# A change to a kernel

A Trainium2 kernel in raw Bass. Each change is traced through the code before it is run; then its result is given, and at the end why.

## The inputs

From the reference program:

~~~python
kernel_name = 'mk_gnn_resnorm_d1_gnn_r32_ecaa13'
_drawn_inputs = setup_inputs
def setup_inputs(seed: int=0):
    np.random.seed(seed)
    _w = jnp.asarray
    def _rec_inputs():
        import jax
        import jax.numpy as jnp
        _gk = jax.random.key(seed)
        x = -7.329e-05 + 0.9999 * jax.random.normal(jax.random.fold_in(_gk, 1), (50000, 512), jnp.float32)
        _s = jax.random.randint(jax.random.fold_in(_gk, 2), (12500,), 0, 50000, jnp.int32)
        _d = jax.random.randint(jax.random.fold_in(_gk, 3), (12500,), 0, 50000, jnp.int32)
        _loop = jnp.arange(50000, dtype=jnp.int32)
        src = jnp.concatenate([_s, _d, _loop])
        dst = jnp.concatenate([_d, _s, _loop])
        _o = jnp.argsort(dst, stable=True)
        src = src[_o]
        dst = dst[_o]
        return (x, src, dst)
    x, src, dst = _rec_inputs()
    def _L0_gnn_setup():
        import jax, jax.numpy as jnp
        import numpy as np
        N = 3125
        E = 25000
        D_IN = 512
        D_OUT = 512
        EPS = 1e-05
        key = jax.random.key(seed)
        k = jax.random.split(key, 7)
        x = jax.random.normal(k[0], (N, D_IN), dtype=jnp.float32)
        edge_index = jax.random.randint(k[1], (2, E), 0, N, dtype=jnp.int64)
        W_l = jax.random.normal(k[2], (D_OUT, D_IN), dtype=jnp.float32) * 0.02
        b_l = jnp.zeros((D_OUT,), dtype=jnp.float32)
        W_r = jax.random.normal(k[3], (D_OUT, D_IN), dtype=jnp.float32) * 0.02
        gamma = jnp.ones((D_OUT,), dtype=jnp.float32)
        beta = jnp.zeros((D_OUT,), dtype=jnp.float32)
        return {'x': x, 'edge_index': edge_index, 'W_l': W_l, 'b_l': b_l, 'W_r': W_r, 'gamma': gamma, 'beta': beta}
    _L0_gnn_all = _L0_gnn_setup()
    _L0_gnn_in = {k: v for k, v in _L0_gnn_all.items() if k in ('W_l', 'b_l', 'W_r', 'gamma', 'beta')}
    del _L0_gnn_all
    return {'x': x, 'src': src, 'dst': dst, 'L0_gnn_W_l': _L0_gnn_in['W_l'], 'L0_gnn_b_l': _L0_gnn_in['b_l'], 'L0_gnn_W_r': _L0_gnn_in['W_r'], 'L0_gnn_gamma': _L0_gnn_in['gamma'], 'L0_gnn_beta': _L0_gnn_in['beta']}
def setup_inputs(seed=0):
    import zlib
    import numpy as np
    out = dict(_drawn_inputs(seed))
    spreads = {'L0_gnn_b_l': (0.0, 0.1), 'L0_gnn_gamma': (1.0, 0.2), 'L0_gnn_beta': (0.0, 0.1)}
    factors = {}
    for name, (base, spread) in spreads.items():
        noise = np.random.default_rng([zlib.crc32(name.encode()), seed]).standard_normal(out[name].shape)
        drawn = base * np.exp(spread * noise) if base else spread * noise
        out[name] = jnp.asarray(drawn.astype(out[name].dtype))
    for name, factor in factors.items():
        out[name] = (out[name] * factor).astype(out[name].dtype)
    return out
~~~

## The kernel

This version passes the check below. Parts that the changes do not touch are left out, as marked.

~~~python
from contextlib import ExitStack
import concourse.bass as bass
from concourse import mybir
ALU = mybir.AluOpType
ACT = mybir.ActivationFunctionType
AX = mybir.AxisListType
F32 = mybir.dt.float32
F32R = mybir.dt.float32r
BF16 = mybir.dt.bfloat16
I32 = mybir.dt.int32
U32 = mybir.dt.uint32
P = 128
TG = 5
GR = TG * P
PW = 2 * P
WIN = 10
# ... lines 17 to 21 left out
BEHIND = 1
# ... lines 23 to 26 left out
NB2 = 9
# ... lines 28 to 31 left out
):
    N, D = x.shape
    E = src.shape[0]
    KC = D // P
    G = N // GR
    LAST = N - G * GR
    U = G
    TILES = -(-N // P)
    LAST_ROWS = N - (TILES - 1) * P
    EB = largest_divisor(E, P)
    NB = E // EB
    BP = largest_divisor(NB, P)
    BC = NB // BP
    HALF = WIN // 2 * U
# ... lines 46 to 50 left out
    h_dram = nc.dram_tensor("h_scratch", (N + 2 * P, D), F32).ap()
    def rows_in(g):
        return LAST if isinstance(g, int) and g == G else P
    def tiles_in(g):
        return 1 if isinstance(g, int) and g == G else TG
    def group_of(t, g):
        if isinstance(g, int) and g == G:
            return t[G * GR:N, :]
        return t[bass.ds(g * GR, GR), :].rearrange("(p t) f -> p t f", t=TG)
    def part_of(tile, g):
        return tile[0:LAST, 0, :] if isinstance(g, int) and g == G else tile
    def stored(g):
        return 8 * (g - g % 2) + 16
    with ExitStack() as ctx:
        def sem(name):
            return ctx.enter_context(nc.semaphore(name))
        def allocator(stack, side="left"):
            return lambda name, shape, dt: stack.enter_context(nc.sbuf_tensor(name, shape, dt, side=side))
# ... lines 69 to 72 left out
        ones_ff = sb("ones_ff", [P, P], F32)
# ... lines 74 to 81 left out
        scale_b = sb("scale_b", [P, D], F32)
        vec_b = sb("vec_b", [P, 3, D], F32)
# ... lines 84 to 91 left out
        wc = {part: s1(f"wc_{part}", [P, KC, D], F32R) for part in ("hi", "lo")}
        wl = {part: s1(f"wl_{part}", [P, KC, D], F32R) for part in ("hi", "lo")}
# ... lines 94 to 108 left out
        w_raw = s0("w_raw", [P, 2, KC, D], F32)
# ... lines 110 to 116 left out
        before = s0("before", [BP, BC, U], BF16)
# ... lines 118 to 145 left out
        acc1 = sr("acc1", [P, TG, D], F32)
        acc2 = sr("acc2", [P, TG, D], F32)
        hs = sr("hs", [P, 2, TG, D], F32)
# ... lines 149 to 160 left out
        earlier = sg("earlier", [P, P], F32)
# ... lines 162 to 167 left out
        xn = sr("xn", [P, 2, D], F32)
        xf = sr("xf", [P, 2, 2, D], F32)
        xe = sr("xe", [P, D], F32)
        xe_hi = sr("xe_hi", [P, D], F32R)
        xe_lo = sr("xe_lo", [P, D], F32R)
        dd = sr("dd", [P, 2, D], F32)
        zz = sr("zz", [P, 2, D], F32)
# ... lines 175 to 181 left out
        hx = s2("hx", [P, NB2, 2, TG, D], F32)
        hb = [hx[:, i, 0] for i in range(NB2)]
        xb = [hx[:, i, 1] for i in range(NB2)]
        bn = [hb[NB2 - 1][:, i, :] for i in range(5)]
        sum2 = s2("sum2", [P, 4, 8], F32)
        ssq2 = s2("ssq2", [P, 4, 8], F32)
        nm2 = s2("nm2", [P, 4, 8], F32)
        sd2 = s2("sd2", [P, 4, 8], F32)
        rs2 = s2("rs2", [P, 4, 8], F32)
        nr2 = s2("nr2", [P, 4, 8], F32)
# ... lines 192 to 198 stand in the diff
        s_wc, s_wch, s_wcl, s_wlh, s_wll = (sem(n) for n in ("wc_summed", "wc_hi", "wc_lo", "wl_hi", "wl_lo"))
        s_pv, s_gv = sem("vector_step"), sem("general_vector_step")
        s_tot, s_base, s_before, s_first, s_pick = (sem(n) for n in (
            "blocks_counted", "blocks_summed", "blocks_before", "first_blocks", "picks_ready"))
        s_cast, s_parts, s_win, s_got = (sem(n) for n in ("parts_cast", "parts_ready", "windows_picked", "windows_copied"))
        s_slot0, s_rank, s_member, s_xrank = (sem(n) for n in (
            "slots_marked", "slots_ranked", "extras_marked", "extras_ranked"))
        s_cov, s_covs, s_flag, s_clear = (sem(n) for n in (
            "edges_covered", "cover_summed", "left_over_ready", "sums_cleared"))
        s_xt = [sem(f"xT_loaded{b}") for b in range(2)]
        s_xh, s_xlp, s_xld = sem("x_hi_ready"), sem("x_lo_by_pool"), sem("x_lo_by_vector")
        s_dm, s_ev = sem("h_summed"), sem("h_copied")
        s_st = [sem(f"h_stored{b}") for b in range(2)]
        s_hot, s_slot, s_ct, s_idx, s_wgt = (sem(n) for n in (
            "one_hots_built", "slots_filled", "slots_copied", "indices_ready", "weights_ready"))
        s_is = sem("index_steps")
        s_gn = [sem(f"rows_gathered{h}") for h in range(2)]
        s_gf = [sem(f"neighbours_gathered{h}") for h in range(2)]
        s_ge = sem("extras_gathered")
        s_go = sem("gather_allowed")
        s_t, s_xeh, s_xel, s_spread = (sem(n) for n in (
            "differences_begun", "extras_hi", "extras_lo", "spread_ready"))
        s_e, s_d, s_x, s_dh, s_dl, s_z, s_ze = (sem(n) for n in (
            "extras_spread", "differences_ready", "differences_transposed", "dT_hi_ready", "dT_lo_ready",
            "z_summed", "z_copied"))
        s_sc = [sem(f"z_added{h}") for h in range(2)]
        s_sl = [sem(f"h_loaded{b}") for b in range(2)]
        s_a1, s_sq, s_a2 = sem("sums_taken"), sem("squares_ready"), sem("squares_taken")
        s_fz, s_fzd = sem("dump_cleared"), sem("dump_set")
        s_zero, s_zf, s_blk, s_sle, s_eq, s_er, s_sg, s_ss, s_sp, s_sa, s_scg = (sem(n) for n in (
            "zeros_ready", "general_sums_cleared", "block_free", "edges_loaded", "same_row_steps", "repeats_found",
            "sources_gathered", "sums_gathered", "block_summed", "sums_added", "sums_scattered"))
        s_ml, s_mc, s_mm, s_ms, s_mnext = (sem(n) for n in (
            "sums_loaded", "mean_steps", "means_ready", "means_stored", "means_written"))
        s_c = [sem(f"general_{n}") for n in ("loaded", "difference", "transposed", "hi", "lo", "product", "added",
                                             "stored", "squared", "taken")]
# ... lines 235 to 245 stand in the diff
        def turns():
            return range(-EARLY, G + LAG + 1)
        later = [(g, t) for g in range(FRONT, G + 1) for t in range(tiles_in(g))]
        def tiles_by(u):
# ... lines 250 to 254 left out
        def lows(u, places):
            return lambda place: [g + 1 for i, (later_by, at) in enumerate(places) if at == place
                                  for n, (g, t) in enumerate(tiles_at(u - later_by)) if n == i and t == 2 and g < G]
        def pair_at(u):
# ... lines 259 to 264 stand in the diff
                b = g % 2 if isinstance(g, int) else None
                sp.dma_start(raw[:, b, :, 0:LAST] if g == G else raw[:, b],
                             xT_part if g == G else xT_whole[g]).then_inc(s_xt[b], 16)
            for s, w, m in ((s_wl_in, wT_l, 0), (s_wr_in, wT_r, 1)):
# ... lines 269 to 281 left out
            with nc.allow_non_contiguous_dma(reason="three short vectors, to each partition"):
                for m, v in enumerate((b_l, gamma, beta)):
                    sp.dma_start(vec_b[:, m], v.rearrange("(o f) -> o f", o=1).to_broadcast([P, D])).then_inc(s_vec, 16)
            sp.wait_ge(s_fz, 1)
            for h in range(2):
                sp.dma_start(h_dram[N + h * P:N + h * P + P, :], scale_b[:]).then_inc(s_fzd, 16)
            def after_group(g, b):
# ... lines 289 to 294 left out
                sp.wait_ge(s_ev, TG * g + tiles_in(g))
                sp.dma_start(group_of(h_dram, g), part_of(h_out[:, b], g)).then_inc(s_st[b], 16)
            for g in range(FRONT):
                after_group(g, g % 2)
            def load_sums(g):
                b = g % 2
                sp.wait_ge(s_st[b], stored(g))
                last = min(g + BEHIND, U - 1)
                for h in range(2):
                    sp.wait_ge(s_sc[h], 16 * (last + 1))
                if g >= 2:
                    sp.wait_ge(s_a2, g - 1)
                sp.dma_start(part_of(hs[:, b], g), group_of(h_dram, g)).then_inc(s_sl[b], 16)
            def load2_h(k):
# ... lines 309 to 315 stand in the diff
            def load_early():
                sp.wait_ge(s_dm, TG * G + 1)
                sp.wait_ge(s_ev, TG * G + 1)
                sp.wait_ge(s_st[0], stored(G))
# ... lines 320 to 324 left out
            with sp.If(sp.value_load(left_over[0:1, 0:1], min_val=0, max_val=1) > 0):
# ... lines 326 to 333 left out
                sp.dma_start(sum_dram[N - LAST_ROWS:N, :], e_sum[0:LAST_ROWS, :]).then_inc(s_zf, 16)
                sp.wait_ge(s_zf, 16 * TILES)
                sp.sem_inc(s_blk, 1)
                with sp.Fori(0, NB) as n:
# ... lines 338 to 342 left out
                    sp.dma_start(e_row[0:EB, 0:EB], dst.bitcast(U32)[bass.ds(n * EB, EB)]
                                 .rearrange("(o p) -> o p", o=1).to_broadcast([EB, EB])).then_inc(s_sle, 16)
                sp.wait_ge(s_blk, NB + 1)
                def mean_tile(d, n):
# ... lines 347 to 349 left out
                    sp.dma_start(mean_dram[rows, :], e_x[0:n, 0:D]).then_inc(s_ms, 16)
# ... lines 351 to 358 left out
                def correct(g):
                    sp.dma_start(part_of(hs[:, 0], g), group_of(mean_dram, g)).then_inc(s_c[0], 16)
                    sp.dma_start(part_of(hs[:, 1], g), group_of(x, g)).then_inc(s_c[0], 16)
                    sp.dma_start(part_of(h_out[:, 0], g), group_of(h_dram, g)).then_inc(s_c[0], 16)
                    sp.wait_ge(s_c[6], TG * g + tiles_in(g))
                    sp.dma_start(group_of(h_dram, g), part_of(h_out[:, 0], g)).then_inc(s_c[7], 16)
# ... lines 365 to 372 left out
            with sp.Else():
                for u in turns():
                    for g, t in tiles_at(u):
                        if t == tiles_in(g) - 1:
# ... lines 377 to 381 left out
            sp.wait_ge(s_done, 1)
            for k in range(KEPT, NB2 - 1):
                load2_h(k)
                load2_x(k)
            sp.wait_ge(s_bnr, 1)
            load2_h(NB2 - 1)
# ... lines 388 to 395 stand in the diff
                    load2_x(k + NB2)
# ... lines 397 to 403 stand in the diff
                n, i = rows_in(g), (b + t) % 2
                cols = slice(t * P, t * P + n)
                if t == 0:
                    if isinstance(g, int) and g <= FRONT:
# ... lines 408 to 413 left out
                for kc in range(KC):
# ... lines 415 to 418 left out
                    pe.matmul(pd[i][0:n, :], hi, wc["hi"][:, kc, :], start=kc == 0, stop=False)
                    pe.matmul(pd[i][0:n, :], hi, wc["lo"][:, kc, :], start=False, stop=False)
                    last = pe.matmul(pd[i][0:n, :], lo, wc["hi"][:, kc, :], start=False, stop=kc == KC - 1)
                last.then_inc(s_dm, 1)
            def sum_blocks():
                pe.wait_ge(s_const, 2)
                pe.wait_ge(s_tot, 1)
                pe.matmul(psl[0:BP, 0:BC], tri[0:BP, 0:BP], tot_b[:], start=True, stop=False)
                for s in range(1, BC):
                    last = pe.matmul(psl[0:BP, s:BC], ones_b[0:BP, 0:BP], tot_b[:, 0:BC - s], start=False, stop=s == BC - 1)
                last.then_inc(s_base, 1)
            def find_first():
                pe.wait_ge(s_before, 1)
                for c in range(BC):
                    last = pe.matmul(p6[:, 0:U], ones_b[0:BP, :], before[:, c, :], start=c == 0, stop=c == BC - 1)
                last.then_inc(s_first, 1)
            def pick_windows(a):
# ... lines 436 to 442 left out
                for j in range(2):
                    for c in range(BC):
                        last = pe.matmul(banks[a % 3][j][0:EB, 0:HALF], part_b[:, a, c, :],
                                         pick[:, c, j * WIN // 2:(j + 1) * WIN // 2, :].rearrange("p w u -> p (w u)"),
                                         start=c == 0, stop=c == BC - 1)
                    last.then_inc(s_win, 1)
            def half(t, j):
                return t[0:EB, j * WIN // 2:(j + 1) * WIN // 2, :].rearrange("p w u -> p (w u)")
            def rank_slots():
                pe.wait_ge(s_slot0, 1)
                pe.wait_ge(s_got, 14)
                for j in range(2):
                    last = pe.matmul(banks[0][j][0:EB, 0:HALF], tri[0:EB, 0:EB], half(b2["slot"], j), start=True, stop=True)
                last.then_inc(s_rank, 1)
            def rank_extras():
                pe.wait_ge(s_member, 1)
                for j in range(2):
                    pe.matmul(banks[1][j][0:EB, 0:HALF], tri[0:EB, 0:EB], half(b2["member"], j), start=True, stop=False)
                    last = pe.matmul(banks[1][j][0:EB, 0:HALF], ones_b[0:EB, 0:EB], half(b2["sofar"], j),
                                     start=False, stop=True)
                last.then_inc(s_xrank, 1)
            def sum_cover():
                pe.wait_ge(s_cov, 1)
                pe.matmul(p6[0:1, 0:1], cov[0:EB, 0:1], ones_ff[0:EB, 0:1], start=True, stop=False)
                pe.matmul(p6[0:1, 0:1], qs[0:BP, :], ones_ff[0:BP, 0:1], start=False, stop=True).then_inc(s_covs, 1)
# ... lines 468 to 482 left out
            def fill_slots(u):
                pe.wait_ge(s_hot, u + 1)
                pe.wait_ge(s_ct, u + 1)
                for h in range(2):
                    for i in range(HW[h]):
                        pe.matmul(psl[:, 8 * h:8 * h + 6], hot[0:EB, HW[0] * h + i, :], vals[0:EB, i + H1 * h, u, :],
                                  start=i == 0, stop=i == HW[h] - 1)
                for w in range(WIN):
                    last = pe.matmul(psl[:, 16:20], hotx[0:EB, w, :], valsx[0:EB, w, u, :], start=w == 0, stop=w == WIN - 1)
                last.then_inc(s_slot, 1)
            def spread_extras(u, h):
# ... lines 494 to 499 left out
                pe.matmul(pe_[:], to, xe_hi[:], start=True, stop=False)
                pe.matmul(pe_[:], to, xe_lo[:], start=False, stop=True).then_inc(s_e, 1)
            def transpose_difference(u, h):
# ... lines 503 to 505 left out
                for kc in range(KC):
                    last = pe.transpose(px[:, kc * P:(kc + 1) * P], dd[:, h, kc * P:(kc + 1) * P], ident[:])
                last.then_inc(s_x, 1)
            def times_wl(out_bank, n):
                for kc in range(KC):
# ... lines 511 to 513 left out
                    last = pe.matmul(out_bank[0:n, :], lo, wl["hi"][:, kc, :], start=False, stop=kc == KC - 1)
                return last
            def correction(u, h):
                if 2 * u + h == 0:
                    pe.wait_ge(s_wll, KC)
                pe.wait_ge(s_dl, 2 * u + h + 1)
# ... lines 520 to 525 stand in the diff
                    for b in range(2):
                        for t in range(TG):
                            product(2 * q + (FRONT + b), b, t)
                product(G, G % 2, 0)
                with pe.Fori(0, NB) as n:
                    pe.wait_ge(s_eq, 3 * n + 2)
                    pe.wait_ge(s_sg, 16 * n + 16)
                    pe.matmul(pe_[0:EB, :], same[0:EB, 0:EB], e_x[0:EB, 0:D], start=True, stop=True)
                    pe.matmul(psl[0:EB, 0:CW - D], same[0:EB, 0:EB], e_x[0:EB, D:CW], start=True,
                              stop=True).then_inc(s_sp, 1)
                def correct(g, t):
                    n = rows_in(g)
# ... lines 538 to 541 left out
                    for kc in range(KC):
                        last = pe.transpose(px[:, kc * P:kc * P + n], hs[0:n, 0, t, kc * P:(kc + 1) * P], ident[0:n, 0:n])
                    last.then_inc(s_c[2], 1)
                    pe.wait_ge(s_c[4], TG * g + t + 1)
                    if t > 0 or not isinstance(g, int):
                        pe.wait_ge(s_c[6], TG * g + t)
                    times_wl(pz, n).then_inc(s_c[5], 1)
                pe.wait_ge(s_wll, KC)
                with pe.Fori(0, G) as g:
# ... lines 551 to 556 stand in the diff
                    def plain(i):
                        for g, t in tiles[i:i + 1]:
                            product(g, g % 2, t)
                    if a is not None:
                        spread_extras(a, 0)
# ... lines 562 to 569 left out
                    if a is not None:
                        transpose_difference(a, 1)
                    plain(3)
                    if a is not None:
                        correction(a, 1)
# ... lines 575 to 585 stand in the diff
                n = LAST if isinstance(g, int) and g == G else GR
                if kc == 0:
                    act.wait_ge(s_xt[b], 8 * (g - b) + 16)
                    if not isinstance(g, int) or g >= 2:
                        act.wait_ge(s_dm, TG * g - TG)
                act.activation(x_hi[:, b, kc, 0:n], raw[:, b, kc, 0:n], ACT.Copy).then_inc(s_xh, 1)
            def copy_h(g, b, t):
                n = rows_in(g)
# ... lines 594 to 596 left out
                act.activation(h_out[0:n, b, t, :], pd[(b + t) % 2][0:n, :], ACT.Copy).then_inc(s_ev, 1)
            def copy_window(a):
# ... lines 599 to 601 left out
                for j in range(2):
                    act.activation(got[0:EB, a, j * WIN // 2:(j + 1) * WIN // 2, :].rearrange("p w u -> p (w u)"),
                                   banks[a % 3][j][0:EB, 0:HALF], ACT.Copy).then_inc(s_got, 1)
            for kc in range(KC):
                act.wait_ge(s_wc, kc + 1)
                act.activation(wc["hi"][:, kc, :], w_raw[:, 1, kc, :], ACT.Copy).then_inc(s_wch, 1)
# ... lines 608 to 612 left out
            for g in range(FRONT):
                for t in range(TG):
# ... lines 615 to 617 left out
                    if g == 0 and t < KC:
                        act.activation(wl["hi"][:, t, :], w_raw[:, 0, t, :], ACT.Copy).then_inc(s_wlh, 1)
                    for a in between.get((g, t), ()):
                        copy_window(a)
            def extras_high(u):
# ... lines 623 to 625 left out
                act.activation(xe_hi[:], xe[:], ACT.Copy).then_inc(s_xeh, 1)
            def difference_high(u, h):
# ... lines 628 to 630 left out
                act.activation(dT_hi[:].rearrange("p c r -> p (c r)"), px[:], ACT.Copy).then_inc(s_dh, 1)
            def copy_z(u, h):
# ... lines 633 to 636 left out
                act.activation(zz[:, h, :], pz[:], ACT.Copy, scale=wgt[:, u % 4, h:h + 1]).then_inc(s_ze, 1)
            def square(g, t):
                n = rows_in(g)
                if t == 0:
                    act.wait_ge(s_a1, g + 1)
                act.activation(hs[0:n, g % 2, t, :], hs[0:n, g % 2, t, :], ACT.Square).then_inc(s_sq, 1)
            act.wait_ge(s_flag, 1)
            with act.If(act.value_load(left_over[0:1, 0:1], min_val=0, max_val=1) > 0):
# ... lines 645 to 650 left out
                for g in range(G - 2, G + 1):
                    for t in range(tiles_in(g)):
# ... lines 653 to 655 left out
                def correct(g):
                    for t in range(tiles_in(g)):
                        n = rows_in(g)
# ... lines 659 to 661 left out
                        act.activation(dT_hi[:, :, 0:n], px[:].rearrange("p (c r) -> p c r", c=KC)[:, :, 0:n],
                                       ACT.Copy).then_inc(s_c[3], 1)
                    act.wait_ge(s_c[6], TG * g + tiles_in(g))
                    act.activation(part_of(hs[:, 1], g), part_of(h_out[:, 0], g), ACT.Square).then_inc(s_c[8], 1)
# ... lines 666 to 668 left out
            with act.Else():
                for u in turns():
                    a, s, sp_ = pair_at(u), sums_at(u), sums_at(u - 1)
                    tiles = tiles_at(u)
# ... lines 673 to 679 left out
                    if sp_ is not None:
                        for t in range(3, tiles_in(sp_)):
# ... lines 682 to 684 left out
                    plain(tiles[0:2])
# ... lines 686 to 688 left out
                    plain(tiles[2:4])
                    if pair_at(u + 1) is not None:
                        extras_high(u + 1)
                    if s is not None:
                        for t in range(min(3, tiles_in(s))):
                            square(s, t)
# ... lines 695 to 707 stand in the diff
                act.activation(sd2[0:n, k % 4, 0:tiles_in(k)], ssq2[0:n, k % 4, 0:tiles_in(k)], ACT.Sqrt,
                               bias=eps_c[0:n], scale=1.0 / D).then_inc(s_sd, 1)
            def normalise(k):
                i, n = k % NB2, rows_in(k)
                act.wait_ge(s_rs, k + 1)
                for t in range(tiles_in(k)):
                    act.activation(hb[i][0:n, t, :], xb[i][0:n, t, :], ACT.Identity, bias=nr2[0:n, k % 4, t:t + 1],
                                   scale=rs2[0:n, k % 4, t:t + 1]).then_inc(s_oa, 1)
# ... lines 716 to 722 stand in the diff
            steps = {s_pv: 0, s_gv: 0, s_is: 0}
            def link(ins, s=s_pv):
                steps[s] += 1
                ins.then_inc(s, 1)
# ... lines 727 to 731 left out
            dve.memset(scale_b[:], 0.0).then_inc(s_fz, 1)
# ... lines 733 to 736 left out
            for kc in range(KC):
                dve.tensor_tensor(w_raw[:, 1, kc, :], w_raw[:, 0, kc, :], w_raw[:, 1, kc, :], ALU.add).then_inc(s_wc, 1)
# ... lines 739 to 750 left out
            link(dve.tensor_tensor(e1["loop"][:], e1["end"][:], e1["self"][:], ALU.mult))
            dve.scalar_tensor_tensor(e1["slot"][:], e1["loop"][:], 0.5, e1["start"][:], ALU.is_lt, ALU.mult)
            dve.tensor_tensor(e1["pure"][:], e1["loop"][:], e1["start"][:], ALU.mult)
            dve.scalar_tensor_tensor(e1["code"][:], e1["loop"][:], 2.0, e1["start"][:], ALU.mult, ALU.add)
            link(dve.scalar_tensor_tensor(e1["bad"][:], e1["unsorted"][:], -float(E), e1["start"][:], ALU.mult, ALU.add))
            link(dve.tensor_reduce(tot[:], e1["slot"][:], AX.X, ALU.add))
            dve.tensor_copy(tot_b[:], tot[:]).then_inc(s_tot, 1)
            link(dve.tensor_tensor(e1["bad"][:], e1["bad"][:], e1["pure"][:], ALU.add))
            dve.tensor_reduce(qs[0:BP], e1["bad"][:], AX.XY, ALU.add)
            dve.tensor_scalar(part_b[:, 0], e1["code"][:], 1.0, None, ALU.add)
# ... lines 761 to 765 left out
            dve.tensor_copy(base_f[:], psl[0:BP, 0:BC])
            link(dve.tensor_tensor(last_f[:], psl[0:BP, 0:BC], tot[:], ALU.add))
            for c in range(BC):
                last = dve.tensor_scalar(before[:, c, :], d256[0:BP, :], last_f[:, c:c + 1], None, ALU.is_ge)
            last.then_inc(s_before, 1)
# ... lines 771 to 773 left out
            dve.tensor_copy(part_b[:, 1], base_i[:, 1].unsqueeze(2).to_broadcast([BP, BC, EB]))
            dve.tensor_copy(part_b[:, 2], base_i[:, 2].unsqueeze(2).to_broadcast([BP, BC, EB])).then_inc(s_parts, 1)
            dve.wait_ge(s_first, 1)
            link(dve.tensor_copy(first_s[:], p6[:, 0:U]))
            for c in range(BC):
                last = dve.tensor_tensor(pick[:, c], first_s[0:BP].unsqueeze(1).to_broadcast([BP, WIN, U]),
                                         block_id[0:BP, c].unsqueeze(2).to_broadcast([BP, WIN, U]), ALU.is_equal)
            last.then_inc(s_pick, 1)
# ... lines 782 to 785 left out
            def each(t):
                return t[a].unsqueeze(1).to_broadcast([EB, WIN, U])
# ... lines 788 to 793 left out
            link(dve.scalar_tensor_tensor(vb, bhi, 256.0, blo, ALU.mult, ALU.add))
            dve.scalar_tensor_tensor(active, code, 0.5, va, ALU.is_ge, ALU.mult)
            link(dve.tensor_tensor(vb, vb, vd, ALU.add))
            link(dve.tensor_tensor(vb, vb, each(d256_1), ALU.subtract))
            dve.wait_ge(s_got, 14)
            link(dve.scalar_tensor_tensor(va, dhi, 256.0, dlo, ALU.mult, ALU.add))
            link(dve.tensor_tensor(va, va, each(d640), ALU.subtract))
            link(dve.tensor_scalar(vc, va, -float(GR * BEHIND), None, ALU.is_ge))
            link(dve.scalar_tensor_tensor(vc, va, float(GR * REACH), vc, ALU.is_lt, ALU.mult))
            link(dve.tensor_tensor(va, active, loop, ALU.add))
            dve.tensor_tensor(vc, va, vc, ALU.mult)
            for k, v in enumerate((dhi, shi)):
                dve.scalar_tensor_tensor(vals[a, :, :, k], v, 256.0, vd, ALU.subtract, ALU.mult)
            for k, v in enumerate((dlo, slo)):
                dve.tensor_tensor(vals[a, :, :, 2 + k], v, vd, ALU.mult)
            dve.tensor_copy(vals[a, :, :, 4], active)
            dve.tensor_copy(vals[a, :, :, 5], loop)
            dve.tensor_scalar(valsx[a, :, :, 0], shi, 256.0, None, ALU.subtract)
            dve.tensor_copy(valsx[a, :, :, 2], slo)
            dve.wait_ge(s_rank, 1)
            for j in range(2):
                lot = slice(j * WIN // 2, (j + 1) * WIN // 2)
                last = dve.tensor_tensor(srel[:, lot].rearrange("p w u -> p (w u)"), banks[0][j][a, 0:HALF],
                                         vb[:, lot].rearrange("p w u -> p (w u)"), ALU.add)
            link(last)
# ... lines 819 to 821 left out
            dve.tensor_scalar(rel[a, :, HW[0]:HOTS].rearrange("p u w -> p w u"), srel[:, H1:WIN], float(P), None, ALU.subtract)
# ... lines 823 to 834 left out
            for j in range(2):
                lot = slice(j * WIN // 2, (j + 1) * WIN // 2)
                last = dve.scalar_tensor_tensor(vb[:, lot].rearrange("p w u -> p (w u)"), banks[1][j][a, 0:HALF], 1.0,
# ... lines 838 to 842 left out
            dve.tensor_tensor(cov[a, 0:1], cov[a, 0:1], cov[a, 1:2], ALU.subtract).then_inc(s_cov, 1)
# ... lines 844 to 846 left out
            dve.memset(psl[:], 0.0).then_inc(s_ct, 1)
            def x_low(g, b, kc):
                n = LAST if isinstance(g, int) and g == G else GR
                dve.wait_ge(s_xh, KC * g + kc + 1)
                dve.tensor_tensor(x_lo[:, b, kc, 0:n], raw[:, b, kc, 0:n], x_hi[:, b, kc, 0:n].bitcast(F32),
                                  ALU.subtract).then_inc(s_xld, 1)
            def one_hots(u):
# ... lines 854 to 857 left out
                dve.tensor_tensor(hotx[a], iota1_b[a].unsqueeze(1).to_broadcast([EB, WIN, P]),
                                  xr[a, u].unsqueeze(2).to_broadcast([EB, WIN, P]), ALU.is_equal).then_inc(s_hot, 1)
            def indices(u):
# ... lines 861 to 865 left out
                dve.tensor_copy(ct[:, k, :], psl[:, 0:24]).then_inc(s_ct, 1)
# ... lines 867 to 872 left out
                dve.scalar_tensor_tensor(si[:, k, :], idxf[:, 0:2, 0], float(EMPTY), dump[:], ALU.add, ALU.min).then_inc(s_idx, 1)
                link(dve.tensor_scalar(cmax[:], cnt[:], 1.0, None, ALU.max), s_is)
                link(dve.reciprocal(inv[:], cmax[:]), s_is)
                dve.scalar_tensor_tensor(wgt[:, k, :], cnt[:], 1.0, inv[:], ALU.min, ALU.mult).then_inc(s_wgt, 1)
            def begin(u, h):
# ... lines 878 to 881 left out
                dve.scalar_tensor_tensor(xf[:, b, h, :], xn[:, h, :], ndeg[:, u % 4, h:h + 1], xf[:, b, h, :],
                                         ALU.mult, ALU.add).then_inc(s_t, 1)
            def extras_low(u):
                dve.wait_ge(s_xeh, u + 1)
                dve.tensor_tensor(xe_lo[:], xe[:], xe_hi[:].bitcast(F32), ALU.subtract).then_inc(s_xel, 1)
# ... lines 887 to 889 left out
            def difference(u, h):
# ... lines 891 to 894 left out
                dve.tensor_tensor(dd[:, h, :], pe_[:], xf[:, u % 2, h, :], ALU.add).then_inc(s_d, 1)
            def difference_low(u, h):
# ... lines 897 to 899 left out
                dve.tensor_tensor(dT_lo[:].rearrange("p c r -> p (c r)"), px[:],
                                  dT_hi[:].rearrange("p c r -> p (c r)").bitcast(F32), ALU.subtract).then_inc(s_dl, 1)
            def take_sums(g):
# ... lines 903 to 905 left out
                if g > 0:
                    dve.wait_ge(s_a1, g)
                dve.tensor_tensor(acc1[0:n, 0:t], acc1[0:n, 0:t], hs[0:n, g % 2, 0:t], ALU.add).then_inc(s_a1, 1)
            def take_squares(g):
                n, t = rows_in(g), tiles_in(g)
                dve.wait_ge(s_sq, TG * g + t)
                if g > 0:
                    dve.wait_ge(s_a2, g)
                dve.tensor_tensor(acc2[0:n, 0:t], acc2[0:n, 0:t], hs[0:n, g % 2, 0:t], ALU.add).then_inc(s_a2, 1)
            dve.wait_ge(s_flag, 1)
            with dve.If(dve.value_load(left_over[0:1, 0:1], min_val=0, max_val=1) > 0):
# ... lines 917 to 926 left out
                with dve.Fori(0, NB) as n:
# ... lines 928 to 933 left out
                    dve.scalar_tensor_tensor(earlier[a, 0:EB], iota_0[a, 0:EB], part_g[a], same[a, 0:EB],
                                             ALU.is_lt, ALU.mult).then_inc(s_eq, 1)
# ... lines 936 to 938 left out
                    dve.scalar_tensor_tensor(e_write[a], repeated[a], float(EMPTY), e_dst_f[a], ALU.mult, ALU.add)
                    dve.wait_ge(s_sp, n + 1)
                    dve.wait_ge(s_ss, 16 * n + 16)
                    dve.tensor_tensor(e_sum[a, 0:D], pe_[a, :], e_sum[a, 0:D], ALU.add)
                    dve.tensor_tensor(e_sum[a, D:CW], psl[a, 0:CW - D], e_sum[a, D:CW], ALU.add).then_inc(s_sa, 1)
                def mean_tile(d, n):
                    dve.wait_ge(s_ml, 16 * d + 16)
                    dve.tensor_scalar(e_count[0:n], e_sum[0:n, D:D + 1], 1.0, None, ALU.max).then_inc(s_mc, 1)
                    dve.wait_ge(s_mc, 2 * d + 1)
                    dve.reciprocal(e_count[0:n], e_count[0:n]).then_inc(s_mc, 1)
                    dve.wait_ge(s_mc, 2 * d + 2)
                    dve.tensor_scalar(e_x[0:n, 0:D], e_sum[0:n, 0:D], e_count[0:n], None, ALU.mult).then_inc(s_mm, 1)
# ... lines 951 to 953 left out
                def correct(g):
                    m, tiles = rows_in(g), tiles_in(g)
                    dve.wait_ge(s_c[0], 48 * g + 48)
                    dve.tensor_tensor(hs[0:m, 0, 0:tiles], hs[0:m, 0, 0:tiles], hs[0:m, 1, 0:tiles],
                                      ALU.subtract).then_inc(s_c[1], 1)
                    for t in range(tiles):
                        dve.wait_ge(s_c[3], TG * g + t + 1)
                        dve.tensor_tensor(dT_lo[:, :, 0:m], px[:].rearrange("p (c r) -> p c r", c=KC)[:, :, 0:m],
                                          dT_hi[:, :, 0:m].bitcast(F32), ALU.subtract).then_inc(s_c[4], 1)
                        dve.wait_ge(s_c[5], TG * g + t + 1)
                        dve.tensor_tensor(h_out[0:m, 0, t, :], pz[0:m, :], h_out[0:m, 0, t, :], ALU.add).then_inc(s_c[6], 1)
                    dve.wait_ge(s_c[6], TG * g + tiles)
                    dve.tensor_tensor(acc1[0:m, 0:tiles], acc1[0:m, 0:tiles], h_out[0:m, 0, 0:tiles], ALU.add)
                    dve.wait_ge(s_c[8], g + 1)
                    dve.tensor_tensor(acc2[0:m, 0:tiles], acc2[0:m, 0:tiles], hs[0:m, 1, 0:tiles], ALU.add).then_inc(s_c[9], 1)
# ... lines 969 to 972 left out
                dve.sem_inc(s_done, 1)
            with dve.Else():
# ... lines 975 to 1002 left out
                    x_lows(3)
                    if 0 <= u + 2 < U:
                        indices(u + 2)
                take_squares(G)
# ... lines 1007 to 1020 stand in the diff
            link(dve.tensor_tensor(scale_b[:], bn[4], vec_b[:, 1], ALU.mult))
            link(dve.tensor_tensor(bn[1], bn[1], scale_b[:], ALU.mult))
            link(dve.tensor_tensor(p6[:], bn[1], vec_b[:, 2], ALU.add))
# ... lines 1024 to 1029 stand in the diff
            def sum_y(k, t):
                i, n, m = k % NB2, rows_in(k), TG * k + t
                dve.wait_ge(s_add, m + 1)
                dve.scalar_tensor_tensor(xb[i][0:n, t, :], turn[m % len(turn)][0:n, :], 0.0, xb[i][0:n, t, :],
                                         ALU.max, ALU.add, accum_out=sum2[0:n, k % 4, t:t + 1]).then_inc(s_y, 1)
# ... lines 1035 to 1044 stand in the diff
                shift(k, 0)
                for t in range(tiles):
                    if t + 1 < tiles:
                        shift(k, t + 1)
# ... lines 1049 to 1055 stand in the diff
                return pool.iota(t, pattern, base=base, channel_multiplier=channel, allow_small_or_imprecise_dtypes=True)
            pool.memset(ident[:], 0.0)
            pool.memset(tri[:], 1.0)
            pool.memset(ones_ff[:], 1.0)
            pool.memset(ones_b[:], 1.0).then_inc(s_pool0, 1)
# ... lines 1061 to 1072 left out
            number(dump[:], [[P, 2]], N, 1).then_inc(s_const, 1)
            def x_low(g, b, kc):
                n = LAST if isinstance(g, int) and g == G else GR
                pool.wait_ge(s_xh, KC * g + kc + 1)
                pool.tensor_tensor(x_lo[:, b, kc, 0:n], raw[:, b, kc, 0:n],
                                   x_hi[:, b, kc, 0:n].bitcast(F32), ALU.subtract).then_inc(s_xlp, 1)
            for kc in range(KC):
                pool.wait_ge(s_wch, kc + 1)
                pool.tensor_tensor(wc["lo"][:, kc, :], w_raw[:, 1, kc, :], wc["hi"][:, kc, :].bitcast(F32),
                                   ALU.subtract).then_inc(s_wcl, 1)
# ... lines 1083 to 1085 left out
            for kc in range(KC):
                pool.wait_ge(s_wlh, kc + 1)
                pool.tensor_tensor(wl["lo"][:, kc, :], w_raw[:, 0, kc, :], wl["hi"][:, kc, :].bitcast(F32),
                                   ALU.subtract).then_inc(s_wll, 1)
# ... lines 1090 to 1094 left out
            pool.memset(acc1[:], 0.0)
            pool.memset(acc2[:], 0.0).then_inc(s_clear, 1)
            def indexed(out, table, of, index, scatter=False):
                by = bass.IndirectOffsetOnAxis(ap=index, axis=0)
# ... lines 1099 to 1101 left out
            with pool.If(left > 0):
# ... lines 1103 to 1106 left out
                with pool.Fori(0, NB) as n:
                    pool.wait_ge(s_sle, 48 * n + 48)
                    pool.sem_inc(s_go, 1)
                    indexed(e_x[0:EB, 0:D], x[:, :], N, e_src[0:EB, :]).then_inc(s_sg, 16)
                    indexed(e_sum[0:EB, :], sum_dram[:, :], N, e_dst[0:EB, :]).then_inc(s_ss, 16)
                    pool.wait_ge(s_sa, n + 1)
                    pool.sem_inc(s_go, 1)
                    indexed(e_sum[0:EB, :], sum_dram[:, :], N, e_write[0:EB, :], scatter=True).then_inc(s_scg, 16)
                    pool.wait_ge(s_scg, 16 * n + 16)
                    pool.sem_inc(s_blk, 1)
            with pool.Else():
# ... lines 1118 to 1121 left out
                def gather(u, h):
                    k, b = u % 4, u % 2
                    if h == 0:
# ... lines 1125 to 1127 left out
                        indexed(xe[:], x[:, :], N, gi[:, k, 4:5]).then_inc(s_ge, 16)
# ... lines 1129 to 1132 left out
                    indexed(xn[:, h, :], x[:, :], N, gi[:, k, 2 * h:2 * h + 1]).then_inc(s_gn[h], 16)
                    indexed(xf[:, b, h, :], x[:, :], N, gi[:, k, 2 * h + 1:2 * h + 2]).then_inc(s_gf[h], 16)
                def add_z(u, h):
# ... lines 1136 to 1143 left out
                    pool.indirect_dma_start(out=h_dram[:, :], out_offset=by, in_=zz[:, h, :], in_offset=None,
                                            bounds_check=N + 2 * P - 1, oob_is_err=True,
                                            compute_op=ALU.add).then_inc(s_sc[h], 16)
                for u in turns():
# ... lines 1148 to 1150 left out
                    if pair_at(u + 1) is not None:
                        gather(u + 1, 0)
                    if pair_at(u + 1) is not None:
                        gather(u + 1, 1)
# ... lines 1155 to 1183 stand in the diff
    from concourse.bass_utils import run_bass_kernel_spmd
    x = inputs["x"]
    n, d = x.shape
    whole = n // GR * GR
# ... lines 1188 to 1207 left out
~~~

## The check

Each version is built for the chip and then run in the instruction-level simulator with its race detector on. The run must end, and the outputs must be finite and agree with the reference within bounds. A version can fail by a data race, a semaphore race, a deadlock, NaN or inf, wrong values, a read of memory that it has not written, or a refusal by the build. The simulator fills memory that was never written with NaN and refuses most reads of bytes that still belong to an earlier tile.

## Change 1, to the kernel above

~~~diff
--- before.py
+++ after.py
@@ -192,7 +192,8 @@
         pd = [ps("pd0"), ps("pd1")]
         pe_, px, pz, psl, p6, p7 = (ps(n) for n in ("pe", "px", "pz", "psl", "p6", "p7"))
         banks = [(pe_, px), (pz, psl), (p6, p7)]
-        turn = [pe_, px, pz, psl, p7, *pd]
+        turn = [pe_, px, pz, psl, *pd]
+        inverse = [p7[:, 8 * r:8 * r + 8] for r in range(4)]
         s_wl_in, s_wr_in, s_src, s_dst, s_vec = (sem(n) for n in (
             "wl_loaded", "wr_loaded", "src_loaded", "dst_loaded", "vec_loaded"))
         s_pad, s_const, s_pool0 = sem("padding_set"), sem("constants_ready"), sem("pool_step")
@@ -235,11 +236,12 @@
         s_done, s_bs, s_b1, s_b2, s_bnr = (sem(n) for n in (
             "phase_one_done", "columns_summed", "bn_vector", "bn_scalar", "bn_ready"))
         s_h2 = [sem(f"h2_loaded{i}") for i in range(NB2)]
+        s_h2e = sem("h2_end_loaded")
         s_x2 = [sem(f"x2_loaded{i}") for i in range(NB2)]
         s_os = [sem(f"out_stored{i}") for i in range(NB2)]
-        s_mul, s_add, s_y, s_nm, s_q2, s_sd, s_rs, s_oa, s_od = (sem(n) for n in (
-            "scaled", "shifted", "y_ready", "mean_ready", "squares2_ready", "deviation_ready", "inverse_ready",
-            "normalised_by_act", "normalised_by_dve"))
+        s_mul, s_add, s_y, s_nm, s_q2, s_sd, s_rs, s_oa, s_od, s_on = (sem(n) for n in (
+            "scaled", "shifted", "y_ready", "mean_ready", "squares2_ready", "deviation_ready", "offset_ready",
+            "normalised_by_act", "inverse_ready", "normalised_by_dve"))
         block = ctx.enter_context(nc.Block())
         def lo_by_dve(g):
             return KC * g - KC * FRONT + 1
@@ -259,6 +261,24 @@
             return u if 0 <= u < U else None
         def sums_at(u):
             return u - LAG if 0 <= u - LAG <= G else None
+        def fine(k):
+            return k < 1 or k >= G - 1
+        def pieces(k):
+            return ((0, 2), (2, TG)) if k == G - 1 else ((0, tiles_in(k)),)
+        def scales(k):
+            return [(t, t + 1) for t in range(tiles_in(k))] if k < 2 or fine(k) else [(0, tiles_in(k))]
+        def scaled(k, t):
+            return sum(len(scales(j)) for j in range(k)) + 1 + [a <= t < b for a, b in scales(k)].index(True)
+        def means(k, t):
+            return sum(tiles_in(j) if fine(j) else 1 for j in range(k)) + 1 + (t if fine(k) else 0)
+        def by_vector(k):
+            return k in (G - 2, G)
+        def by_act(k):
+            return sum(tiles_in(j) for j in range(k + 1) if not by_vector(j))
+        def piece_of(t, k, a, b):
+            return group_of(t, k)[:, a:b, :] if k < G else group_of(t, k)
+        def piece(tile, k, a, b):
+            return tile[:, a:b, :] if k < G else part_of(tile, k)
         @block.sync
         def _(sp):
             def load_xT(g):
@@ -309,7 +329,8 @@
                 i = k % NB2
                 if k >= NB2:
                     sp.wait_ge(s_os[i], 16 * (k // NB2))
-                sp.dma_start(part_of(hb[i], k), group_of(h_dram, k)).then_inc(s_h2[i], 16)
+                for a, b in pieces(k):
+                    sp.dma_start(piece(hb[i], k, a, b), piece_of(h_dram, k, a, b)).then_inc(s_h2[i] if a == 0 else s_h2e, 16)
             def load2_x(k):
                 i = k % NB2
                 sp.dma_start(part_of(xb[i], k), group_of(x, k)).then_inc(s_x2[i], 16)
@@ -388,8 +409,12 @@
             load2_x(NB2 - 1)
             def store2(k):
                 i = k % NB2
-                sp.wait_ge(s_oa, TG * k + tiles_in(k))
-                sp.dma_start(group_of(out, k), part_of(hb[i], k)).then_inc(s_os[i], 16)
+                for a, b in pieces(k):
+                    if by_vector(k):
+                        sp.wait_ge(s_on, 1 + (k == G) * TG + b - 1)
+                    else:
+                        sp.wait_ge(s_oa, by_act(k) - tiles_in(k) + b)
+                    sp.dma_start(piece_of(out, k, a, b), piece(hb[i], k, a, b)).then_inc(s_os[i], 16)
             for k in range(G + 1):
                 store2(k)
                 if k + NB2 <= G:
@@ -397,7 +422,7 @@
                 if k >= 1 and k - 1 + NB2 <= G:
                     load2_h(k - 1 + NB2)
             for i in range(NB2):
-                sp.wait_ge(s_os[i], 16 * len(range(i, G + 1, NB2)))
+                sp.wait_ge(s_os[i], 16 * sum(len(pieces(k)) for k in range(i, G + 1, NB2)))
         @block.tensor
         def _(pe):
             def product(g, b, t):
@@ -520,6 +545,10 @@
                 if 2 * u + h > 0:
                     pe.wait_ge(s_ze, 2 * u + h)
                 times_wl(pz, P).then_inc(s_z, 1)
+            def sum_columns(m, acc, tiles):
+                for t in tiles:
+                    last = pe.matmul(pd[m][:], ones_ff[:], acc[:, t, :], start=t == 1, stop=t == 0)
+                return last
             pe.wait_ge(s_flag, 1)
             with pe.If(pe.value_load(left_over[0:1, 0:1], min_val=0, max_val=1) > 0):
                 with pe.Fori(0, (G - FRONT) // 2) as q:
@@ -551,6 +580,11 @@
                     for t in range(TG):
                         correct(g, t)
                 correct(G, 0)
+                pe.wait_ge(s_done, 1)
+                for m, acc in enumerate((acc1, acc2)):
+                    sum_columns(m, acc, range(1, TG))
+                    last = sum_columns(m, acc, (0,))
+                last.then_inc(s_bs, 1)
             with pe.Else():
                 for u in turns():
                     a, tiles = pair_at(u), tiles_at(u)
@@ -575,11 +609,14 @@
                     if u + 2 < U:
                         fill_slots(u + 2)
                     plain(4)
-            pe.wait_ge(s_done, 1)
-            for m, acc in enumerate((acc1, acc2)):
-                for t in range(TG):
-                    last = pe.matmul(pd[m][:], ones_ff[:], acc[:, t, :], start=t == 0, stop=t == TG - 1)
-            last.then_inc(s_bs, 1)
+                pe.wait_ge(s_a1, G)
+                sum_columns(0, acc1, range(1, TG))
+                pe.wait_ge(s_a2, G)
+                sum_columns(1, acc2, range(1, TG))
+                pe.wait_ge(s_a1, G + 1)
+                sum_columns(0, acc1, (0,))
+                pe.wait_ge(s_a2, G + 1)
+                sum_columns(1, acc2, (0,)).then_inc(s_bs, 1)
         @block.scalar
         def _(act):
             def x_high(g, b, kc):
@@ -695,13 +732,21 @@
                     if a is not None:
                         copy_z(a, 1)
             act.wait_ge(s_bs, 1)
-            act.activation(bn[0], pd[0][:], ACT.Copy, scale=1.0 / N).then_inc(s_b2, 1)
-            act.wait_ge(s_b1, 3)
+            act.activation(bn[1], pd[0][:], ACT.Square, scale=1.0 / N).then_inc(s_b2, 1)
+            act.wait_ge(s_b1, 2)
             act.activation(bn[3], bn[2], ACT.Sqrt, bias=eps_c[:]).then_inc(s_b2, 1)
+            def means2(k, a, b):
+                n, r = rows_in(k), k % 4
+                act.wait_ge(s_y, TG * k + b)
+                act.activation(nm2[0:n, r, a:b], sum2[0:n, r, a:b], ACT.Copy, scale=-1.0 / D).then_inc(s_nm, 1)
             def squares2(k):
                 i, n = k % NB2, rows_in(k)
-                act.wait_ge(s_nm, k + 1)
+                if not fine(k):
+                    means2(k, 0, tiles_in(k))
                 for t in range(tiles_in(k)):
+                    if fine(k):
+                        means2(k, t, t + 1)
+                    act.wait_ge(s_nm, means(k, t))
                     act.activation(hb[i][0:n, t, :], xb[i][0:n, t, :], ACT.Square, bias=nm2[0:n, k % 4, t:t + 1],
                                    accum_out=ssq2[0:n, k % 4, t:t + 1]).then_inc(s_q2, 1)
                 act.wait_ge(s_q2, TG * k + tiles_in(k))
@@ -716,7 +761,7 @@
             for k in range(G + 2):
                 if k <= G:
                     squares2(k)
-                if k >= 1:
+                if k >= 1 and not by_vector(k - 1):
                     normalise(k - 1)
         @block.vector
         def _(dve):
@@ -1007,14 +1052,13 @@
                 dve.wait_ge(s_a1, G + 1)
                 dve.wait_ge(s_a2, G + 1)
                 dve.sem_inc(s_done, 1)
+            dve.wait_ge(s_bs, 1)
+            dve.wait_ge(s_vec, 48)
             dve.wait_ge(s_b2, 1)
-            dve.tensor_tensor(bn[1], bn[0], bn[0], ALU.mult).then_inc(s_b1, 1)
+            dve.scalar_tensor_tensor(bn[2], pd[1][:], 1.0 / N, bn[1], ALU.mult, ALU.subtract).then_inc(s_b1, 1)
             dve.wait_ge(s_b1, 1)
-            dve.scalar_tensor_tensor(bn[2], pd[1][:], 1.0 / N, bn[1], ALU.mult, ALU.subtract).then_inc(s_b1, 1)
-            dve.wait_ge(s_b1, 2)
             dve.tensor_scalar(bn[2], bn[2], 0.0, None, ALU.max).then_inc(s_b1, 1)
-            dve.wait_ge(s_vec, 48)
-            dve.tensor_tensor(bn[0], bn[0], vec_b[:, 0], ALU.add)
+            dve.scalar_tensor_tensor(bn[0], pd[0][:], 1.0 / N, vec_b[:, 0], ALU.mult, ALU.add)
             dve.wait_ge(s_b2, 2)
             link(dve.reciprocal(bn[4], bn[3]))
             dve.tensor_tensor(bn[1], vec_b[:, 0], bn[0], ALU.subtract)
@@ -1024,6 +1068,7 @@
             dve.sem_inc(s_bnr, 1)
             def shift(k, t):
                 i, n, m = k % NB2, rows_in(k), TG * k + t
+                dve.wait_ge(s_mul, scaled(k, t))
                 if m >= len(turn):
                     dve.wait_ge(s_y, m - len(turn) + 1)
                 dve.tensor_tensor(turn[m % len(turn)][0:n, :], hb[i][0:n, t, :], p6[0:n, :], ALU.add).then_inc(s_add, 1)
@@ -1035,10 +1080,18 @@
             def invert(k):
                 n, r, t = rows_in(k), k % 4, tiles_in(k)
                 dve.wait_ge(s_sd, k + 1)
-                dve.reciprocal(rs2[0:n, r, 0:t], sd2[0:n, r, 0:t]).then_inc(s_od, 1)
+                dve.reciprocal(inverse[r][0:n, 0:t], sd2[0:n, r, 0:t]).then_inc(s_od, 1)
+                dve.reciprocal(rs2[0:n, r, 0:t], sd2[0:n, r, 0:t])
+                dve.wait_ge(s_od, k + 1)
+                dve.tensor_tensor(nr2[0:n, r, 0:t], nm2[0:n, r, 0:t], inverse[r][0:n, 0:t], ALU.mult).then_inc(s_rs, 1)
+            def normalise(k):
+                i, n = k % NB2, rows_in(k)
+                dve.wait_ge(s_rs, k + 1)
+                for t in range(tiles_in(k)):
+                    dve.tensor_scalar(hb[i][0:n, t, :], xb[i][0:n, t, :], nm2[0:n, k % 4, t:t + 1], rs2[0:n, k % 4, t:t + 1],
+                                      ALU.add, ALU.mult).then_inc(s_on, 1)
             for k in range(G + 1):
                 tiles = tiles_in(k)
-                dve.wait_ge(s_mul, k + 1)
                 dve.wait_ge(s_x2[k % NB2], 16 * (k // NB2) + 16)
                 if k >= 4:
                     dve.wait_ge(s_oa, TG * (k - 3))
@@ -1049,7 +1102,10 @@
                     sum_y(k, t)
                 if k >= 1:
                     invert(k - 1)
+                    if by_vector(k - 1):
+                        normalise(k - 1)
             invert(G)
+            normalise(G)
         @block.gpsimd
         def _(pool):
             def number(t, pattern, base, channel):
@@ -1155,29 +1211,14 @@
                     if p is not None:
                         add_z(p, 0)
             pool.wait_ge(s_bnr, 1)
-            def scale(k):
-                i, n, t = k % NB2, rows_in(k), tiles_in(k)
-                pool.wait_ge(s_h2[i], 16 * (k // NB2) + 16)
-                pool.tensor_tensor(hb[i][0:n, 0:t], hb[i][0:n, 0:t], scale_b[0:n].unsqueeze(1).to_broadcast([n, t, D]),
-                                   ALU.mult).then_inc(s_mul, 1)
-            def mean(k):
-                n, r, t = rows_in(k), k % 4, tiles_in(k)
-                pool.wait_ge(s_y, TG * k + t)
-                pool.tensor_scalar(nm2[0:n, r, 0:t], sum2[0:n, r, 0:t], -1.0 / D, None, ALU.mult).then_inc(s_nm, 1)
-            def offset(k):
-                n, r, t = rows_in(k), k % 4, tiles_in(k)
-                pool.wait_ge(s_nm, k + 1)
-                pool.wait_ge(s_od, k + 1)
-                pool.tensor_tensor(nr2[0:n, r, 0:t], nm2[0:n, r, 0:t], rs2[0:n, r, 0:t], ALU.mult).then_inc(s_rs, 1)
-            scale(0)
-            scale(1)
             for k in range(G + 1):
-                if k + 2 <= G:
-                    scale(k + 2)
-                mean(k)
-                if k >= 1:
-                    offset(k - 1)
-            offset(G)
+                i, n = k % NB2, rows_in(k)
+                for j, (a, b) in enumerate(scales(k)):
+                    pool.wait_ge(s_h2[i], 16 * (k // NB2) + 16)
+                    if any(0 < p[0] < b for p in pieces(k)):
+                        pool.wait_ge(s_h2e, 16)
+                    pool.tensor_tensor(hb[i][0:n, a:b], hb[i][0:n, a:b],
+                                       scale_b[0:n].unsqueeze(1).to_broadcast([n, b - a, D]), ALU.mult).then_inc(s_mul, 1)
 def kernel(**inputs):
     import numpy as np
     import concourse.bacc as bacc
~~~

### Trace

**Step 1, the hunks in order.**
- PSUM: `turn` drops `p7` (7 banks to 6); `inverse` gives four 8-column views of `p7`.
- Semaphores: `s_h2e` and `s_on` are new; the names of `s_rs` and `s_od` change.
- Helpers: `fine`, `pieces`, `scales`, `scaled`, `means`, `by_vector`, `by_act`, `piece_of`, `piece`.
- sync: `load2_h` and `store2` split group 77; the final `s_os` wait changes.
- tensor: `sum_columns` goes inside both branches. The Else branch waits on `s_a1`/`s_a2` instead of `s_done`.
- scalar: it squares the mean into `bn[1]`, takes over `nm2`, and skips two groups in normalise.
- vector: new batch-norm prologue, per-tile `s_mul` waits, `invert` also forms `nr2`, new `normalise`.
- gpsimd: only the scaling remains, in finer parts for some groups.

**Step 2, constants.** N=50000 and GR=640 give G=78, LAST=80, U=78, TG=5. Group 78 has one tile of 80 rows. `fine` holds for 0, 77 and 78. `by_vector` holds for 76 and 78. Only group 77 has two pieces, (0,2) and (2,5).

**Step 3, column sums.** Does each bank receive one proper group? `start=t == 1, stop=t == 0` over tiles 1,2,3,4 and then 0 starts once and stops once. `pd[0]` and `pd[1]` are separate banks, so interleaving the two groups clears no bits of the other. Does DVE write `acc1` while PE reads it? `s_a1` reaches 78 after `take_sums(77)`. The remaining `take_sums(78)` writes `acc1[0:80, 0:1]`, tile 0 only, while PE reads tiles 1 to 4. Tile 0 waits for `s_a1` at `G + 1`. `acc2` has the same form. In the If branch `pe.wait_ge(s_done, 1)` remains.

**Step 4, is `pd[0]` free when PE restarts it without `s_done`?** Its last reader is ACT's copy of tile (78,0). `s_a1` at 78 needs `take_sums(77)`, hence the load of sums 77. That load waits in `load_sums` for `s_sc[h]` at 16*(min(78,77)+1)=1248, every z addition. Those need ACT's `copy_z(77, ·)`, which signals `s_ze`. `later` hands out groups from FRONT onward, ahead of the pair that uses them, so ACT's copy of group 78 precedes in its FIFO queue. The body of `tiles_at` is left out; the structure points to an ordered chain, and the exact turn is not printed.

**Step 5, is `hb[8]`, the home of `bn`, free when ACT writes it after `s_bs`?** `s_bs` now follows `s_a1` and `s_a2` at 79. Those are the same two values after which DVE does `dve.sem_inc(s_done, 1)`. Nothing is released earlier than before in terms of completed work.

**Step 6, batch-norm values.** ACT writes `bn[1]` = (sum/N)² and sets `s_b2` to 1. DVE waits for `s_bs` and `s_b2`, then forms `bn[2]` from `pd[1]` and `bn[1]`, so `s_b1` is 1. The in-place max waits for 1 and brings `s_b1` to 2. ACT's Sqrt waits for 2. Two increments meet a wait for 2, so no hang. `bn[0]` = `pd[0]`/N + b_l takes one PSUM and one SBUF input, which is legal. ACT's read of `pd[0]` has ended by `s_b2` at 1, so there is no bank collision. Is `bn[0]` visible to `bn[1] = vec_b - bn[0]`? A linked reciprocal stands between them. The rest of `link` is left out; likely it waits for the reciprocal's increment, which comes after `bn[0]` in DVE's queue and so covers it. `s_vec` at 48 is waited for before `vec_b` is used.

**Step 7, `s_mul`.** GpSimd gives five increments for group 0, five for group 1, one for each of 2 to 76, five for 77 and one for 78. `scaled(0,0)`=1, `scaled(1,4)`=10, `scaled(2,t)`=11, `scaled(77,0)`=5+5+75+1=86, `scaled(77,4)`=90, `scaled(78,0)`=91. All match the running count.

**Step 8, group 77's loads.** Slot 5, 77//9=8. The first piece brings `s_h2[5]` to 144, which is the value of 16*8+16. The second goes to `s_h2e`. GpSimd waits for `s_h2e` when 2 < b, that is from tile 2 on. Tiles 0 and 1 touch only the first piece. Both loads wait for `s_os[5]` at 128, the eight stores of 5 to 68.

**Step 9, the turn ring.** Six banks: shift m waits for `s_y` at m-5. `sum_y` runs at most two tiles behind `shift`, so m=6 waits for `s_y`=1, long issued. `p7` has no phase-two writer other than `inverse`. Its four views span 32 of the bank's 512 columns, and only DVE touches it there.

**Step 10, `nm2` on ACT.** Group 0 counts 1 to 5, group 1 gives 6, group 76 gives 81, group 77 gives 82 to 86 and group 78 gives 87. `means(76,t)`=5+75+1=81 and `means(78,0)`=87 agree. `means2` waits for `s_y` at 5k+b, so `sum2` is complete. Can it overwrite `nm2` of k-4 while DVE reads it? `invert(k-4)` and the vector normalise run in iteration k-3, before `sum_y(k)` in DVE's strict FIFO. The `s_y` wait therefore covers it. `sd2` is covered by the same wait.

**Step 11, `invert`.** `inverse[r]` is written with `s_od`. DVE waits for k+1 before reading it, with one PSUM input beside `nm2`. The output is fp32, so the PSUM write is legal. `rs2` is written earlier in the queue than the product that increments `s_rs`. Both ACT's and DVE's normalise wait for `s_rs` at k+1. Overwriting `rs2`/`nr2` of k-4: the wait `s_oa` at TG*(k-3) must still be meetable with groups 76 and 78 missing. At k=77 it is 370, groups 0 to 73; at k=78 it is 375, groups 0 to 74. Neither needs group 76.

**Step 12, vector normalise.** (xb + nm2) * rs2 equals xb*rs2 + nr2. ACT's squares in the same `hb` ended before `s_sd`, which `invert` waited for. `s_on` runs 1 to 5 for group 76 and 6 for group 78.

**Step 13, stores.** Group 75 waits for `s_oa` 380 and group 76 for `s_on` 5. Group 77 waits for `by_act(77)`=385, so 382 and then 385. Group 78 waits for `s_on` 1+5+1-1=6. The first piece of 77 reads tiles 0 and 1 while ACT writes 2 to 4: disjoint. The final wait for slot 5 is 16*(8+2)=160, matching ten stores. That full count is unambiguous.

**Step 14, cycles.** ACT at iteration k needs `sum_y(k)`, then `s_rs` k from `invert(k-1)`. DVE at k needs ACT's normalise(k-4) and `s_sd` k from `squares2(k-1)`. Each points backward. GpSimd depends only on loads, which depend on earlier stores. No waiter remains for the removed GpSimd work.

**Step 15, weighing.** No fault was found. The riskiest new access is PE restarting `pd[0]` under `s_a1` at G alone; it is closed by `sp.wait_ge(s_sc[h], 16 * (last + 1))` and ACT's queue order, with the placement of tiles in left-out lines. The forecast is that the version passes.

Verdict before the run: it passes the check (chance of passing: 86 in 100).

### Result

The version passed the check. It also gave the right result on a Trainium2 chip.

## Why change 1 passed

A near version failed with a data race:

~~~text
PsumBankConflict: PSUM bank conflict (core 0): DVE READ(pd0) and the earlier Activation READ(pd0) both use PSUM bank 0, partitions 0-31, and nothing orders them: the earlier instruction is Activation instruction #1511 and engine DVE is only synchronized with Activation instructions through #1510.
Prior Instruction I-16134 : ACT Activation wait:S[columns_summed]>=1 out=[dt.float32@hx_set+41472:[[46080, 128], [1, 512]]] in=[dt.float32@pd0_set:[[512, 128], [1, 512]], 0, 0.00002, 0] func=ActivationFunctionType.Square  update:S[bn_scalar]++1
[cut]
~~~

From that version to this one:

~~~diff
--- before.py
+++ after.py
@@ -237,4 +237,5 @@
             "phase_one_done", "columns_summed", "bn_vector", "bn_scalar", "bn_ready"))
         s_h2 = [sem(f"h2_loaded{i}") for i in range(NB2)]
+        s_h2e = sem("h2_end_loaded")
         s_x2 = [sem(f"x2_loaded{i}") for i in range(NB2)]
         s_os = [sem(f"out_stored{i}") for i in range(NB2)]
@@ -330,5 +331,5 @@
                     sp.wait_ge(s_os[i], 16 * (k // NB2))
                 for a, b in pieces(k):
-                    sp.dma_start(piece(hb[i], k, a, b), piece_of(h_dram, k, a, b)).then_inc(s_h2[i], 16)
+                    sp.dma_start(piece(hb[i], k, a, b), piece_of(h_dram, k, a, b)).then_inc(s_h2[i] if a == 0 else s_h2e, 16)
             def load2_x(k):
                 i = k % NB2
@@ -1054,9 +1055,9 @@
             dve.wait_ge(s_bs, 1)
             dve.wait_ge(s_vec, 48)
-            dve.scalar_tensor_tensor(bn[0], pd[0][:], 1.0 / N, vec_b[:, 0], ALU.mult, ALU.add)
             dve.wait_ge(s_b2, 1)
             dve.scalar_tensor_tensor(bn[2], pd[1][:], 1.0 / N, bn[1], ALU.mult, ALU.subtract).then_inc(s_b1, 1)
             dve.wait_ge(s_b1, 1)
             dve.tensor_scalar(bn[2], bn[2], 0.0, None, ALU.max).then_inc(s_b1, 1)
+            dve.scalar_tensor_tensor(bn[0], pd[0][:], 1.0 / N, vec_b[:, 0], ALU.mult, ALU.add)
             dve.wait_ge(s_b2, 2)
             link(dve.reciprocal(bn[4], bn[3]))
@@ -1214,6 +1215,7 @@
                 i, n = k % NB2, rows_in(k)
                 for j, (a, b) in enumerate(scales(k)):
-                    loaded = len([p for p in pieces(k) if p[0] < b])
-                    pool.wait_ge(s_h2[i], 16 * (k // NB2 + loaded))
+                    pool.wait_ge(s_h2[i], 16 * (k // NB2) + 16)
+                    if any(0 < p[0] < b for p in pieces(k)):
+                        pool.wait_ge(s_h2e, 16)
                     pool.tensor_tensor(hb[i][0:n, a:b], hb[i][0:n, a:b],
                                        scale_b[0:n].unsqueeze(1).to_broadcast([n, b - a, D]), ALU.mult).then_inc(s_mul, 1)
~~~

The easiest place to break is the batch-norm prologue, where two engines now read `pd[0]`. Once `s_bs` reaches 1, ACT runs `act.activation(bn[1], pd[0][:], ACT.Square, scale=1.0 / N)`, and DVE needs the same bank for `bn[0]`. In this version DVE first passes `dve.wait_ge(s_b2, 1)`, and the Square itself makes that increment, so its read has ended before DVE reads `pd[0]`.

The near version placed the `bn[0]` line above that wait, behind only `s_bs` and `s_vec`. Neither orders it after the Square. The message names this pair: DVE READ(pd0) against Activation instruction #1511, whose printed form waits for `columns_summed` and updates `bn_scalar`, with DVE synchronised only through #1510.

The deciding rule is in the message and in the Trainium skill's PSUM page: two engines on one bank and quadrant collide even when both only read. While ACT reads `pd[0]`, the passing order leaves DVE nothing to read before the wait; afterwards it reads `pd[1]`, another bank, and then `pd[0]`.

The trace in hindsight. The forecast was right. Step 6 decided it: "ACT's read of `pd[0]` has ended by `s_b2` at 1". Step 15 ranked PE's restart of `pd[0]` as riskier, while the near run failed on the two readers that step 6 had closed.

Step 14 is false in "GpSimd depends only on loads": `pool.wait_ge(s_bnr, 1)` also stands before the scaling loop. No cycle follows from it. The recounted values 91 for `s_mul`, 87 for `s_nm`, 385 for `s_oa`, 6 for `s_on` and 160 for slot 5 hold.

Step 4 rested on the left-out body of `tiles_at`; the pass settles for the simulator that PE's restart is ordered there. The chip's right result is separate evidence.

To carry over. When a change makes a second engine read a PSUM bank directly, check that it waits for the first engine's access to end, even if both only read; sharing the producer's semaphore does not order the two readers.
